# Graph attention layer with sorted scores, residual addition and layer norm

A Trainium2 kernel in raw Bass, and a series of changes to it. Each change is traced through the code, then its result is given.

The kernel computes row and column scores on the tensor engine, ranks the row scores by comparison counts and the column scores by prefix counts over groups, and uses the ranks to gather adjacency rows and to visit only the blocks where the leaky branch changes inside a block. A loop of 32 steps (`t` from 0 to 31, two halves of 16 blocks) accumulates weights in PSUM banks 0 to 3, turns them into attention on the scalar and vector engines, and adds the products into the `bt` banks 4 to 7. The result is transposed, scattered by rank into `d_b` with 16 indirect DMAs, loaded back as `Bs`, split into two fp16 parts in `B16`, and multiplied by the adjacency again. The vector engine then adds `x` and normalises each row. Five engine queues run independently, and named semaphores order every hand-over between them.

## The inputs

The reference program's inputs, by name, type and shape:

~~~text
x: float32 [2048, 128]
adj: float32 [2048, 2048]
L0_gnn_W: float32 [128, 128]
L0_gnn_a: float32 [1, 256]
~~~

## The kernel

This version passes the check below.

~~~python
import concourse.bass as bass
from concourse import mybir
from contextlib import ExitStack
import numpy as np
P = 128
W = 512
FEAT = 128
SLOPE = 0.01
EPS = 1e-5
NONE = 30000.0
TINY = 1e-18
NODES = 2048
NB = NODES // P
NS = 2 * NB - 1
BATCH = ((0, 8), (8, 16), (16, 20), (20, 24), (24, 28), (28, NS))
EARLY = 3
LOGS_AT = {0: 3, 4: 4, 8: 5}
EXPS_AT = {1: 3, 5: 4, 9: 5}
LOWS_AT = {2: 3, 6: 4, 10: 5}
CROW = 8
WEIGHTS = {n: (2 * (n - 10), 2 * (n - 10) + 1) for n in range(10, NB)}
AHEAD = 3
LRING = 3
LAG = 2
XG = 4
SUMS_AT = tuple((0,) if t == 0 else (1, 2) if t == 1 else (t + 1,) if t < NB - 1 else () for t in range(NB))
R = 128
R2 = 96
DSCALE = 8 * float(np.log(2.0))
def constants():
    q = np.arange(P)
    b = (q % 32) // NB
    cols = [np.where(b == 0, 1.0, SLOPE), np.where(b == 0, q % NB, -(q % NB)), 1.0 - b, -1.0 * b]
    rows = np.concatenate([np.arange(NB) + NB - 1.0, np.arange(NS) * 1.0, np.arange(NB) * P, np.arange(NB) * P + P - 1.0])
    cst = np.concatenate([np.stack(cols, 1), np.broadcast_to(rows, (P, rows.size))], 1).astype(np.float32)
    before = (q[:, None] < q[None, :]).astype(np.float32)
    ids = np.stack(np.broadcast_arrays(np.arange(NB)[None, :], q[:, None]), 2).astype(np.float32)
    return cst, before, ids
def graph_attention_layernorm(nc, xT, x, adjT, w, wT, a2, cst, before, ids, out):
    F32 = mybir.dt.float32
    F16 = mybir.dt.float16
    BF16 = mybir.dt.bfloat16
    I32 = mybir.dt.int32
    U32 = mybir.dt.uint32
    ALU = mybir.AluOpType
    ACT = mybir.ActivationFunctionType
    AX = mybir.AxisListType
    N = NODES
    NC = N // W
    H = N // 2
    NG = 3
    ctx = ExitStack()
    with ctx:
        def sb(name, shape, dt=F32):
            return ctx.enter_context(nc.sbuf_tensor(name, shape, dt))
        def sem(name):
            return ctx.enter_context(nc.semaphore(name))
        def dram(name, shape, dt=F32):
            return nc.dram_tensor(name, shape, dt, kind="Internal").ap()
        A = sb("A", [P, 2, NB, 2, H], F16)
        stage = sb("stage", [P, NG * H])
        rrow = sb("rrow", [P, N])
        crow = sb("crow", [P, N])
        D = sb("D", [P, 2, NS, P], F16)
        xws = sb("xws", [P, N])
        tmp = sb("tmp", [P, N])
        spare = sb("spare", [P, H])
        wgt = sb("wgt", [P, N], F16)
        sums = sb("sums", [P, N], F16)
        E = sb("E", [P, NB, R], F16)
        c99 = sb("c99", [P, NB])
        ebias = sb("ebias", [P, NB])
        zlate = sb("zlate", [P, W])
        rs = sb("rs", [P, NB])
        cs = sb("cs", [P, NB])
        ranku = sb("ranku", [P, NB], U32)
        rest = sb("rest", [P, NB])
        rest2 = sb("rest2", [P, NB])
        perm = sb("perm", [P, 2, 3, NB], U32)
        onesb = sb("onesb", [P, 1], BF16)
        rslot = sb("rslot", [P, NS])
        cstt = sb("cstt", [P, 4 + NB + NS + 2 * NB])
        ident = sb("ident", [P, P])
        a2s = sb("a2s", [P, 2])
        split = sb("split", [P, 2, NB], U32)
        sc = sb("sc", [P, 8])
        lohi = sb("lohi", [P, 2, NB], I32)
        jk = sb("jk", [P, NS], I32)
        epst = sb("epst", [P, 2])
        rstd = sb("rstd", [P, NB])
        incl = spare[:, 0:NB * NB]
        sortw = spare[:, NB * NB:2 * NB * NB]
        place = sortw[:, 0:2 * NB].rearrange("p (i b) -> p i b", i=2)
        grp = sortw[:, 2 * NB:3 * NB]
        eexp = sortw[:, 3 * NB:5 * NB].rearrange("p (i b) -> p i b", i=2)
        rank = sortw[:, 5 * NB:7 * NB].rearrange("p (i b) -> p i b", i=2)
        ccol = sortw[:, 7 * NB:8 * NB]
        rcol = sortw[:, 8 * NB:9 * NB]
        steps = spare[:, 512:512 + 2 * NS].rearrange("p (i s) -> p i s", i=2)
        t16 = spare[:, 576:576 + 4 * NB].rearrange("p (i b) -> p i b", i=4)
        stats = spare[:, 640:640 + 6 * NB].rearrange("p (b v) -> p b v", v=6)
        wbias = spare[:, 832:832 + NB]
        mv = spare[:, 768:768 + 2 * NB].rearrange("p (b v) -> p b v", v=2)
        xTs = tmp
        wTs = stage[:, N:N + FEAT]
        ws = stage[:, N + FEAT:N + 2 * FEAT]
        wa = stage[:, N + 2 * FEAT:N + 4 * FEAT].rearrange("p (i q) -> p i q", i=2)
        vals = xws[:, 0:5 * NB].bitcast(BF16).rearrange("p (i b v) -> p i b v", i=2, v=5)
        tri = xws[:, 640:640 + P]
        idt = xws[:, 768:768 + 2 * NB].rearrange("p (b v) -> p b v", v=2)
        less = xws[:, 800:864].bitcast(BF16)
        ones16 = xws[:, 864:928].bitcast(BF16)
        where = xws[:, 928:928 + NB]
        above = xws[:, 944:944 + NB]
        top = xws[:, 960:961]
        left = xws[:, 968:968 + NB]
        rowtop = xws[0:1, 384:384 + P]
        counted = [stage[:, i * H:(i + 1) * H].bitcast(BF16) for i in range(2)]
        cmp3 = xws[:, 1024:1024 + NB * NB].rearrange("p (j b) -> p j b", j=NB)
        spread = xws[:, 1536:1536 + NB * NB]
        onesr = xws[:, 1792:1792 + P]
        flags = [D[:, :, :, :].rearrange("p a s j -> p (a s j)")[:, i * N:(i + 1) * N].bitcast(BF16) for i in range(3)]
        lowhot = flags[0].rearrange("p (b j) -> p b j", b=NB)
        hot = flags[2][:, 0:NB * NB]
        hot3 = hot.rearrange("p (m j) -> p m j", m=NB)
        highhot = flags[2][:, NB * NB:2 * NB * NB].rearrange("p (b h) -> p b h", b=NB)
        moved = flags[1][:, 0:NB * 5 * NB].rearrange("p (b v h) -> p b v h", b=NB, v=5)
        ramp16 = wgt
        raw_late = [A[:, 1, b, :, :].rearrange("p a i -> p (a i)").bitcast(F32) for b in range(NB)]
        raw = raw_late + raw_late[1:] + [spare[:, :]]
        e01 = crow
        lz = [tmp[:, 0:H], tmp[:, H:N]]
        wx = stage[0:R, 0:N]
        L_t = [stage[:, i * H:(i + 1) * H] for i in range(LRING)]
        BT = rrow
        Bn = crow
        Bs = xws
        B16 = D[:, :, 0:NB, :]
        HT = rrow
        xs = stage[:, 0:N]
        y = crow[:, :].rearrange("p (b f) -> p b f", b=NB)
        d_xw = dram("d_xw", [N, FEAT])
        d_b = dram("d_b", [N, FEAT])
        ps = ctx.enter_context(nc.psum_tensor("ps", [P, 8, W], F32))
        num = [ps[:, c, :] for c in range(NC)]
        num2 = [ps[:, 2 * i:2 * i + 2, :].rearrange("p c w -> p (c w)") for i in range(2)]
        sum_bank = [2, 3, 6, 7]
        bt = [ps[:, NC + c, :] for c in range(NC)]
        names = """in_w in_x0 in_x1 in_x2 in_x3 in_ws in_c p_wa wa_sb p_row p_col r_even r_odd rcol_sb ccol_sb p_xw xw_sb xw_out
            const ramp flags flags_used flags_sum vals_r vals_c pv where hots p_place perm_r perm_c rs_ready cs_ready thr hot p_pre top p_top rowtop cmax crow_t crow_sb
            slots_ready mask_ready hi_done hi_dve lo_dve e_zero e_hi e_ready p_sums sums_hi sums_sb
            m_ready e_exp v d_z d_lz d_exp d_lo e01_ready bias_ready w_exp w_hi w_lo num_ready
            lz_ready sq_done ln_done sub_done exp_done att_ready bt_added bt_sb b_t b_sb bt0_sb b_t0 b0_sb b_out
            b_in0 b_in1 bhi_done blo_done ht ht_sb h_t x_in var std y_ready stored""".split()
        names += [f"g{i}" for i in range(NB)] + [f"xws_in{i}" for i in range(NB // XG)]
        S = {n: sem(n) for n in names}
        block = ctx.enter_context(nc.Block())
        def wait_lo(engine, n):
            engine.wait_ge(S["lo_dve"], n + 1)
        def low_part(engine, n):
            h, b = divmod(n, NB)
            return engine.tensor_tensor(A[:, h, b, 1, :], raw[n], A[:, h, b, 0, :], ALU.subtract)
        def batch(i):
            s0, s1 = BATCH[i]
            z = zlate[:, 0:(s1 - s0) * P] if i >= 2 else tmp[:, i * H:(i + 1) * H]
            return (z, [D[:, d, s0:s1, :].rearrange("p s j -> p (s j)") for d in range(2)], s1)
        @block.sync
        def _(sp):
            sp.dma_start(wTs[:, :], wT).then_inc(S["in_w"], 16)
            sp.dma_start(a2s[:, :], a2).then_inc(S["in_w"], 16)
            for c in range(NC):
                sp.dma_start(xTs[:, c * W:(c + 1) * W], xT[:, c * W:(c + 1) * W]).then_inc(S[f"in_x{c}"], 16)
            sp.dma_start(ws[:, :], w).then_inc(S["in_ws"], 16)
            sp.dma_start(tri[:, :], before).then_inc(S["in_c"], 16)
            sp.dma_start(idt[:, :, :], ids).then_inc(S["in_c"], 16)
            sp.dma_start(cstt[:, :], cst).then_inc(S["in_c"], 16)
            sp.wait_ge(S["xw_sb"], 1)
            sp.dma_start(d_xw.rearrange("(b p) f -> p b f", p=P), stage[:, 0:N].rearrange("p (b f) -> p b f", b=NB)
                         ).then_inc(S["xw_out"], 16)
            sp.wait_ge(S["bt_added"], NB * NC)
            sp.dma_start(xs.rearrange("p (b f) -> p b f", b=NB), x.rearrange("(b p) f -> p b f", p=P)).then_inc(S["x_in"], 16)
            sp.wait_ge(S["b_out"], 16 * NB)
            for g in range(2):
                sp.dma_start(Bs[:, g * N // 2:(g + 1) * N // 2].rearrange("p (b f) -> p b f", b=NB // 2),
                             d_b.rearrange("(b p) f -> p b f", p=P)[:, g * NB // 2:(g + 1) * NB // 2, :]).then_inc(S[f"b_in{g}"], 16)
            for c in range(NC):
                sp.wait_ge(S["y_ready"], c + 1)
                sp.dma_start(out.rearrange("(b p) f -> p b f", p=P)[:, 4 * c:4 * c + 4, :],
                             y[:, 4 * c:4 * c + 4, :]).then_inc(S["stored"], 16)
            sp.wait_ge(S["stored"], 16 * NC)
        @block.gpsimd
        def _(pool):
            nc.gpsimd.memset(ident[:, :], 1.0).then_inc(S["const"], 1)
            nc.gpsimd.memset(epst[:, 0:1], EPS).then_inc(S["const"], 1)
            nc.gpsimd.memset(epst[:, 1:2], TINY).then_inc(S["const"], 1)
            nc.gpsimd.memset(E[:, :, :], 0.0).then_inc(S["e_zero"], 1)
            pool.wait_ge(S["const"], 3)
            nc.gpsimd.affine_select(out=ident[:, :], in_=ident[:, :], compare_op=ALU.is_equal, fill=0.0, base=0,
                                    pattern=[[-1, P]], channel_multiplier=1).then_inc(S["const"], 1)
            nc.gpsimd.iota(ramp16[:, :], pattern=[[1, N]], base=0, channel_multiplier=0,
                           allow_small_or_imprecise_dtypes=True).then_inc(S["ramp"], 1)
            nc.gpsimd.memset(onesb[:, :], 1.0).then_inc(S["const"], 1)
            nc.gpsimd.memset(ones16[:, :], 1.0).then_inc(S["pv"], 1)
            nc.gpsimd.memset(onesr[:, :], 1.0).then_inc(S["pv"], 1)
            pool.wait_ge(S["in_c"], 48)
            nc.gpsimd.tensor_scalar(less[:, :], tri[:, :], 1.0, None, ALU.subtract).then_inc(S["pv"], 1)
            nc.gpsimd.tensor_scalar(where, idt[:, :, 0], float(P), None, ALU.mult).then_inc(S["pv"], 1)
            pool.wait_ge(S["pv"], 4)
            nc.gpsimd.tensor_tensor(where, where, idt[:, :, 1], ALU.add).then_inc(S["where"], 1)
            def values(i, col, n, done):
                nc.gpsimd.tensor_copy(vals[:, i, :, 0:2], idt[:, :, :]).then_inc(S["pv"], 1)
                nc.gpsimd.tensor_copy(vals[:, i, :, 2], col[:, :]).then_inc(S["pv"], 1)
                pool.wait_ge(S["pv"], n + 2)
                nc.gpsimd.tensor_tensor(left, col[:, :], vals[:, i, :, 2], ALU.subtract).then_inc(S["pv"], 1)
                pool.wait_ge(S["pv"], n + 3)
                nc.gpsimd.tensor_copy(vals[:, i, :, 3], left).then_inc(S["pv"], 1)
                pool.wait_ge(S["pv"], n + 4)
                nc.gpsimd.tensor_tensor(left, left, vals[:, i, :, 3], ALU.subtract).then_inc(S["pv"], 1)
                pool.wait_ge(S["pv"], n + 5)
                nc.gpsimd.tensor_copy(vals[:, i, :, 4], left).then_inc(S[done], 1)
            pool.wait_ge(S["rcol_sb"], 1)
            values(0, rcol, 4, "vals_r")
            pool.wait_ge(S["ccol_sb"], 1)
            pool.wait_ge(S["vals_r"], 1)
            values(1, ccol, 9, "vals_c")
            pool.wait_ge(S["perm_r"], 1)
            rows = adjT.rearrange("k (h i) -> (k h) i", h=2)
            def fetch(n):
                h, b = divmod(n, NB)
                if NB <= n < 2 * NB - 1:
                    wait_lo(pool, b + 1)
                nc.gpsimd.indirect_dma_start(
                    out=raw[n], out_offset=None, in_=rows,
                    in_offset=bass.IndirectOffsetOnAxis(ap=perm[:, 0, h, b:b + 1], axis=0)).then_inc(S[f"g{b}"], 16)
            for n in range(NB):
                fetch(n)
            pool.wait_ge(S["perm_c"], 1)
            pool.wait_ge(S["xw_out"], 16)
            for b in range(NB):
                if b == NB - 1:
                    pool.wait_ge(S["w_exp"], NB)
                    pool.wait_ge(S["slots_ready"], 1)
                fetch(NB + b)
                nc.gpsimd.indirect_dma_start(
                    out=xws[:, b * FEAT:(b + 1) * FEAT], out_offset=None, in_=d_xw,
                    in_offset=bass.IndirectOffsetOnAxis(ap=perm[:, 1, 2, b:b + 1], axis=0)).then_inc(S[f"xws_in{b // XG}"], 16)
            for b in range(NB):
                if b == 0:
                    pool.wait_ge(S["b0_sb"], 1)
                if b >= NB // 2 and b % 4 == 0:
                    pool.wait_ge(S["b_sb"], b // 4 - 1)
                nc.gpsimd.indirect_dma_start(
                    out=d_b, out_offset=bass.IndirectOffsetOnAxis(ap=ranku[:, b:b + 1], axis=0),
                    in_=Bn[:, b * FEAT:(b + 1) * FEAT], in_offset=None).then_inc(S["b_out"], 16)
        def transpose_back(pe, c):
            pe.wait_ge(S["ht_sb"], c + 1)
            for b in range(4 * c, 4 * c + 4):
                mm = nc.tensor.transpose(num[c][:, (b % 4) * P:(b % 4 + 1) * P], HT[:, b * P:(b + 1) * P], ident[:, :])
            mm.then_inc(S["h_t"], 1)
        @block.tensor
        def _(pe):
            pe.wait_ge(S["in_w"], 32)
            nc.tensor.matmul(bt[0][:, 0:2], wTs[:, :], a2s[:, :], start=True, stop=True).then_inc(S["p_wa"], 1)
            pe.wait_ge(S["wa_sb"], 1)
            pe.wait_ge(S["const"], 4)
            def rows_of(c):
                pe.wait_ge(S[f"in_x{c}"], 16)
                nc.tensor.matmul(num[c], wa[:, 1, :], xTs[:, c * W:(c + 1) * W], start=True, stop=True).then_inc(S["p_row"], 1)
            def columns_of_r():
                for b in range(NB):
                    if b % 4 == 0:
                        h, c = divmod(b // 4, 2)
                        pe.wait_ge(S["r_odd"] if c else S["r_even"], h + 1)
                    mm = nc.tensor.transpose(bt[3][:, 32 * b:32 * b + 32], rrow[0:32, b * P:(b + 1) * P], ident[0:32, 0:32])
                mm.then_inc(S["p_col"], 1)
            def column_of_c(b):
                return nc.tensor.matmul(bt[2][:, b:b + 1], xTs[:, b * P:(b + 1) * P], wa[:, 0, 0:1], start=True, stop=True)
            def rows_of_xw(b):
                return nc.tensor.matmul(num[b // 4][:, (b % 4) * P:(b % 4 + 1) * P], xTs[:, b * P:(b + 1) * P], ws[:, :],
                                        start=True, stop=True)
            for c in range(NC):
                rows_of(c)
            columns_of_r()
            pe.wait_ge(S["const"], 5)
            pe.wait_ge(S["in_ws"], 16)
            for b in range(NB):
                fl = flags[b % 3]
                pe.wait_ge(S["flags"], b + 1)
                for kb in range(b, NB):
                    mm = nc.tensor.matmul(bt[0][:, kb:kb + 1], fl[:, kb * P:(kb + 1) * P], onesb[:, :],
                                          start=(b == 0 and kb == 0), stop=(b == NB - 1), skip_group_check=True)
                mm.then_inc(S["flags_used"], 1)
                for k in range(2 * (b % 8), 2 * (b % 8) + 2):
                    mm = column_of_c(k) if b < 8 else rows_of_xw(k)
                if b == 7:
                    mm.then_inc(S["p_col"], 1)
            mm.then_inc(S["p_xw"], 1)
            def place_sorted(i):
                pe.wait_ge(S["hots"], i + 1)
                for b in range(NB):
                    mm = nc.tensor.matmul(bt[1][:, 0:5 * NB], lowhot[:, b, :], moved[:, b, :, :].rearrange("p v h -> p (v h)"),
                                          start=(b == 0), stop=(b == NB - 1))
                mm.then_inc(S["p_place"], 1)
            pe.wait_ge(S["top"], 1)
            nc.tensor.transpose(bt[3][0:1, 0:P], top, ident[:, :]).then_inc(S["p_top"], 1)
            pe.wait_ge(S["rowtop"], 1)
            pe.wait_ge(S["pv"], 4)
            nc.tensor.matmul(bt[2][:, NB * NB:NB * NB + 1], onesr[0:1, :], rowtop[0:1, 0:1], start=True, stop=True).then_inc(S["cmax"], 1)
            place_sorted(0)
            pe.wait_ge(S["rs_ready"], 1)
            nc.tensor.matmul(bt[0][:, 0:NB], onesr[0:1, :], rs[0:1, :], start=True, stop=True).then_inc(S["thr"], 1)
            pe.wait_ge(S["hot"], 1)
            nc.tensor.matmul(bt[2][:, 0:NB * NB], less[:, :], hot[:, :], start=True, stop=True)
            nc.tensor.matmul(bt[3][:, 0:NB * NB], ones16[:, :], hot[:, :], start=True, stop=True).then_inc(S["p_pre"], 1)
            place_sorted(1)
            pe.wait_ge(S["cs_ready"], 1)
            for b in range(NB):
                mm = nc.tensor.matmul(bt[b // 4][:, (b % 4) * P:(b % 4 + 1) * P], cs[:, b:b + 1].to_broadcast([P, P]),
                                      ident[:, :], start=True, stop=True)
            mm.then_inc(S["crow_t"], 1)
            pe.wait_ge(S["e_hi"], 6)
            pe.wait_ge(S["e_ready"], 1)
            pe.wait_ge(S["xw_sb"], 1)
            def add_sums(n):
                h, b = divmod(n, NB)
                wait_lo(pe, n)
                for c in range(2):
                    bank = sum_bank[2 * h + c]
                    nc.tensor.matmul(ps[0:R, bank, :], E[:, b, :], A[:, h, b, 0, c * W:(c + 1) * W],
                                     start=(b == 0), stop=False, skip_group_check=True)
                    mm = nc.tensor.matmul(ps[0:R2, bank, :], E[:, b, 0:R2], A[:, h, b, 1, c * W:(c + 1) * W],
                                          start=False, stop=(b == NB - 1), skip_group_check=True)
                if b == NB - 1:
                    mm.then_inc(S["p_sums"], 1)
            for n in range(NB):
                add_sums(n)
            pe.wait_ge(S["crow_sb"], 1)
            pe.wait_ge(S["w_lo"], 1)
            pe.wait_ge(S["d_lo"], 2)
            HW = W // 2
            def add_num(t):
                h, J = divmod(t, NB)
                bank = 2 * (t % 2)
                lo = pe.value_load(lohi[0:1, 0, J:J + 1], min_val=0, max_val=NB - 1)
                hi1 = pe.value_load(lohi[0:1, 1, J:J + 1], min_val=1, max_val=NB)
                if J == 0:
                    pe.wait_ge(S["sums_sb"], 2 * h + 2)
                if h == 0 and J % 4 == 1:
                    pe.wait_ge(S["d_lo"], 3 + J // 4)
                if t >= 2:
                    pe.wait_ge(S["att_ready"], t - 1)
                for c in range(2):
                    o = h * H + c * W
                    nc.tensor.matmul(num[bank + c][:, 0:HW], wgt[0:R, J * P:(J + 1) * P], sums[0:R, o:o + HW],
                                     start=True, stop=False, skip_group_check=True)
                with pe.Fori(lo, hi1) as k:
                    slot = J + (NB - 1) - k
                    for d, a in ((0, 0), (0, 1), (1, 0)):
                        for c in range(2):
                            nc.tensor.matmul(num[bank + c], D[:, d, bass.ds(slot, 1), :], A[:, h, bass.ds(k, 1), a, c * W:(c + 1) * W],
                                             start=False, stop=False, skip_group_check=True)
                for c in range(2):
                    o = h * H + c * W + HW
                    mm = nc.tensor.matmul(num[bank + c][:, HW:W], wgt[0:R, J * P:(J + 1) * P], sums[0:R, o:o + HW],
                                          start=False, stop=True, skip_group_check=True)
                mm.then_inc(S["num_ready"], 1)
            def add_bt(t):
                h, J = divmod(t, NB)
                if h == 0 and J % XG == 0:
                    pe.wait_ge(S[f"xws_in{J // XG}"], 16 * XG)
                pe.wait_ge(S["att_ready"], t + 1)
                for c in range(2):
                    nc.tensor.matmul(bt[2 * h + c], xws[:, J * FEAT:(J + 1) * FEAT], L_t[t % LRING][:, c * W:(c + 1) * W],
                                     start=(J == 0), stop=(J == NB - 1)).then_inc(S["bt_added"], 1)
            def transpose_b(c, to):
                for b in range(4 * c, 4 * c + 4):
                    mm = nc.tensor.transpose(ps[:, to, (b % 4) * P:(b % 4 + 1) * P], BT[:, b * P:(b + 1) * P], ident[:, :])
                return mm
            for t in range(2 * NB):
                add_num(t)
                if t < NB:
                    for b in SUMS_AT[t]:
                        add_sums(NB + b)
                if t >= LAG:
                    add_bt(t - LAG)
                if t == NB + LAG + 1:
                    pe.wait_ge(S["bt0_sb"], 1)
                    transpose_b(0, NC)
                    transpose_b(1, NC + 1).then_inc(S["b_t0"], 1)
            for t in range(2 * NB - LAG, 2 * NB):
                add_bt(t)
            for c in (2, 3):
                pe.wait_ge(S["bt_sb"], c - 1)
                transpose_b(c, c - 2).then_inc(S["b_t"], 1)
            for c in range(NC):
                for k in range(NB):
                    if c == 0 and k % (NB // 2) == 0:
                        pe.wait_ge(S["blo_done"], k // (NB // 2) + 1)
                    for i, (d, a) in enumerate(((0, 0), (0, 1), (1, 0))):
                        mm = nc.tensor.matmul(bt[c], B16[:, d, k, :], A[:, c // 2, k, a, c % 2 * W:(c % 2 + 1) * W],
                                              start=(k == 0 and i == 0), stop=(k == NB - 1 and i == 2))
                mm.then_inc(S["ht"], 1)
                if c:
                    transpose_back(pe, c - 1)
            transpose_back(pe, NC - 1)
        @block.scalar
        def _(act):
            nc.scalar.preload_act_table_set("natural_log_exp_and_others")
            for c in (0, 2):
                act.wait_ge(S["p_row"], c + 1)
                nc.scalar.copy(rrow[:, c * W:(c + 1) * W], num[c]).then_inc(S["r_even"], 1)
            for b in range(NB):
                act.wait_ge(S["flags"], b + 1)
                if b >= 2:
                    act.wait_ge(S["flags_sum"], b - 1)
                nc.scalar.activation(counted[b % 2][:, b * P:N], flags[b % 3][:, b * P:N], ACT.Copy, accum_out=above[:, b:b + 1]
                                     ).then_inc(S["flags_sum"], 1)
            act.wait_ge(S["p_xw"], 1)
            act.wait_ge(S["flags_sum"], NB)
            nc.scalar.copy(stage[:, 0:N], ps[:, 0:4, :].rearrange("p c w -> p (c w)")).then_inc(S["xw_sb"], 1)
            act.wait_ge(S["m_ready"], 1)
            nc.scalar.activation(eexp[:, 0, :], rs[:, :], ACT.Exp, bias=sc[:, 0:1]).then_inc(S["e_exp"], 1)
            nc.scalar.activation(eexp[:, 1, :], rs[:, :], ACT.Exp, bias=sc[:, 1:2], scale=SLOPE).then_inc(S["e_exp"], 1)
            act.wait_ge(S["e_zero"], 1)
            Ef = E[:, :, :].rearrange("p b r -> p (b r)")
            for g in range(3):
                for br in range(2):
                    o = 32 * g + NB * br
                    nc.scalar.activation(Ef[:, o:o + (R + 1) * (NB - 1) + 1:R + 1], rs[:, :], ACT.Exp, bias=sc[:, br:br + 1],
                                         scale=SLOPE if br else 1.0).then_inc(S["e_hi"], 1)
            def weights(J):
                nc.scalar.activation(wx[:, J * P:(J + 1) * P], crow[0:R, J * P:(J + 1) * P], ACT.Exp, bias=wbias[0:R, J:J + 1],
                                     scale=cstt[0:R, 0:1]).then_inc(S["w_exp"], 1)
            for n in range(NB):
                act.wait_ge(S[f"g{n}"], 16)
                nc.scalar.copy(A[:, 0, n, 0, :], raw[n]).then_inc(S["hi_done"], 1)
                if n == CROW:
                    act.wait_ge(S["crow_t"], 1)
                    nc.scalar.copy(crow[:, :], ps[:, 4:8, :].rearrange("p c w -> p (c w)")).then_inc(S["crow_sb"], 1)
                if n in WEIGHTS:
                    act.wait_ge(S["crow_sb"], 1)
                    act.wait_ge(S["xw_out"], 16)
                    act.wait_ge(S["mask_ready"], 1)
                    for J in WEIGHTS[n]:
                        weights(J)
            act.wait_ge(S["slots_ready"], 1)
            jc = nc.values_load_multi_w_load_instructions(
                jk[0:1, :], engines=[mybir.EngineType.Activation], min_val=0, max_val=(NB - 1) * P,
                skip_runtime_bounds_check_because="a multiple of 128 below N")[1]
            def den_logs(i):
                z, _, s1 = batch(i)
                if i > 2:
                    act.wait_ge(S["d_lo"], i)
                for s in range(BATCH[i][0], s1):
                    o = (s - BATCH[i][0]) * P
                    nc.scalar.activation(z[:, o:o + P], crow[:, bass.ds(jc[s], P)], ACT.Identity, bias=rslot[:, s:s + 1]
                                         ).then_inc(S["d_z"], 1)
            def den_exps(i):
                z, (hi16, _), _ = batch(i)
                act.wait_ge(S["d_lz"], i + 1)
                nc.scalar.activation(hi16, z, ACT.Exp, bias=sc[:, 5:6])
                nc.scalar.activation(z, z, ACT.Exp, bias=sc[:, 5:6]).then_inc(S["d_exp"], 1)
            den_logs(0)
            den_logs(1)
            for J in range(2 * len(WEIGHTS), NB):
                weights(J)
            den_exps(0)
            act.wait_ge(S["w_exp"], NB)
            nc.scalar.copy(wgt[0:R, :], wx).then_inc(S["w_hi"], 1)
            den_exps(1)
            def split_sums(c):
                act.wait_ge(S["p_sums"], c // 2 + 1)
                nc.scalar.copy(sums[0:R, c * W:(c + 1) * W], ps[0:R, sum_bank[c], :]).then_inc(S["sums_hi"], 1)
            def leaky_row(t):
                h, J = divmod(t, NB)
                if t >= 2:
                    act.wait_ge(S["sub_done"], t - 1)
                nc.scalar.activation(lz[t % 2], rrow[:, h * H:(h + 1) * H], ACT.Relu, bias=c99[:, J:J + 1], scale=1.0 - SLOPE
                                     ).then_inc(S["lz_ready"], 1)
            den_logs(2)
            for c in range(2):
                split_sums(c)
            den_exps(2)
            act.wait_ge(S["d_lo"], 2)
            act.wait_ge(S["bias_ready"], 2)
            leaky_row(0)
            act.wait_ge(S["w_lo"], 1)
            for t in range(2 * NB):
                h, J = divmod(t, NB)
                L = L_t[t % LRING]
                act.wait_ge(S["num_ready"], t + 1)
                if t >= LRING:
                    act.wait_ge(S["bt_added"], 2 * (t - LRING + 1))
                nc.scalar.activation(L, num2[t % 2], ACT.Square, scale=1.0 / 256).then_inc(S["sq_done"], 1)
                act.wait_ge(S["sq_done"], t + 1)
                nc.scalar.activation(L, L, ACT.Ln, bias=epst[:, 1:2]).then_inc(S["ln_done"], 1)
                if t == NB + LAG + 2:
                    act.wait_ge(S["b_t0"], 1)
                    nc.scalar.activation(Bn[:, 0:H], ps[:, NC:NC + 2, :].rearrange("p c w -> p (c w)"), ACT.Identity).then_inc(S["b0_sb"], 1)
                if t + 1 < 2 * NB:
                    leaky_row(t + 1)
                act.wait_ge(S["sub_done"], t + 1)
                nc.scalar.activation(L, L, ACT.Exp, bias=ebias[:, J:J + 1]).then_inc(S["exp_done"], 1)
                if t in LOGS_AT:
                    den_logs(LOGS_AT[t])
                if t in EXPS_AT:
                    den_exps(EXPS_AT[t])
                if t in (NB - 4, NB - 3):
                    g = t - (NB - 4)
                    act.wait_ge(S["d_z"], NS)
                    nc.scalar.activation(e01[:, g * H:(g + 1) * H], rrow[:, g * H:(g + 1) * H], ACT.Exp, bias=sc[:, 1:2], scale=SLOPE
                                         ).then_inc(S["e01_ready"], 1)
                if t == NB - 2:
                    for c in (2, 3):
                        split_sums(c)
            def b_out(c):
                act.wait_ge(S["b_t"], c - 1)
                nc.scalar.activation(Bn[:, c * W:(c + 1) * W], num[c - 2], ACT.Identity).then_inc(S["b_sb"], 1)
            for c in (2, 3):
                b_out(c)
            for g in range(2):
                act.wait_ge(S[f"b_in{g}"], 16)
                nc.scalar.copy(B16[:, 0, g * NB // 2:(g + 1) * NB // 2, :].rearrange("p b f -> p (b f)"),
                               Bs[:, g * N // 2:(g + 1) * N // 2]).then_inc(S["bhi_done"], 1)
            for c in range(NC):
                act.wait_ge(S["ht"], c + 1)
                nc.scalar.copy(HT[:, c * W:(c + 1) * W], bt[c]).then_inc(S["ht_sb"], 1)
            for c in range(NC):
                act.wait_ge(S["var"], c + 1)
                nc.scalar.activation(rstd[:, 4 * c:4 * c + 4], mv[:, 4 * c:4 * c + 4, 1], ACT.Sqrt, bias=epst[:, 0:1]
                                     ).then_inc(S["std"], 1)
        @block.vector
        def _(dve):
            chain = [0]
            def link(ins):
                chain[0] += 1
                ins.then_inc(S["v"], 1)
                dve.wait_ge(S["v"], chain[0])
            V = nc.vector
            dve.wait_ge(S["p_wa"], 1)
            V.tensor_copy(wa[:, :, :], bt[0][:, 0:2].unsqueeze(2).to_broadcast([P, 2, P])).then_inc(S["wa_sb"], 1)
            for c in (1, 3):
                dve.wait_ge(S["p_row"], c + 1)
                V.tensor_copy(rrow[:, c * W:(c + 1) * W], num[c]).then_inc(S["r_odd"], 1)
            def rank_step(b):
                if b >= 3:
                    dve.wait_ge(S["flags_used"], b - 2)
                    dve.wait_ge(S["flags_sum"], b - 2)
                fl = flags[b % 3]
                v = rcol[:, b:b + 1]
                m = (b + 1) * P
                if m < N:
                    V.tensor_scalar(fl[:, m:N], rrow[:, m:N], v, None, ALU.is_gt)
                V.scalar_tensor_tensor(fl[:, b * P:m], rrow[:, b * P:m], v, tri[:, :], ALU.is_gt, ALU.mult
                                       ).then_inc(S["flags"], 1)
            def mark_places(i, at):
                link(V.tensor_scalar(split[:, 1, :], at, P - 1, None, ALU.bitwise_and))
                link(V.tensor_scalar(split[:, 0, :], at, 7, None, ALU.logical_shift_right))
                link(V.tensor_copy(place[:, :, :], split[:, :, :]))
                link(V.tensor_tensor(highhot, place[:, 0, :].unsqueeze(2).to_broadcast([P, NB, NB]),
                                     ramp16[:, 0:NB].unsqueeze(1).to_broadcast([P, NB, NB]), ALU.is_equal))
                dve.wait_ge(S["vals_c" if i else "vals_r"], 1)
                V.tensor_tensor(moved, highhot.unsqueeze(2).to_broadcast([P, NB, 5, NB]),
                                vals[:, i, :, :].unsqueeze(3).to_broadcast([P, NB, 5, NB]), ALU.mult)
                for b in range(NB):
                    op = V.tensor_scalar(lowhot[:, b, :], ramp16[:, 0:P], place[:, 1, b:b + 1], None, ALU.is_equal)
                op.then_inc(S["hots"], 1)
            def fetch_places(i, out_col, done, ready):
                dve.wait_ge(S["p_place"], i + 1)
                s5 = bt[1][:, 0:5 * NB].rearrange("p (v b) -> p v b", v=5)
                link(V.tensor_copy(rest2[:, :], s5[:, 1, :]))
                link(V.scalar_tensor_tensor(rest[:, :], s5[:, 0, :], float(P), rest2[:, :], ALU.mult, ALU.add))
                V.tensor_scalar(perm[:, i, 0, :], rest[:, :], 2.0, None, ALU.mult)
                V.tensor_scalar(perm[:, i, 1, :], rest[:, :], 2.0, 1.0, ALU.mult, ALU.add)
                V.tensor_copy(perm[:, i, 2, :], rest[:, :]).then_inc(S[done], 1)
                link(V.tensor_copy(rest2[:, :], s5[:, 4, :]))
                link(V.tensor_tensor(rest2[:, :], s5[:, 3, :], rest2[:, :], ALU.add))
                V.tensor_tensor(out_col[:, :], s5[:, 2, :], rest2[:, :], ALU.add).then_inc(S[ready], 1)
                dve.wait_ge(S[ready], 1)
            dve.wait_ge(S["p_col"], 1)
            V.tensor_copy(rcol[:, :], bt[3][:, 0:W:W // NB]).then_inc(S["rcol_sb"], 1)
            dve.wait_ge(S["rcol_sb"], 1)
            dve.wait_ge(S["r_even"], 2)
            dve.wait_ge(S["r_odd"], 2)
            dve.wait_ge(S["in_c"], 48)
            for b in range(NB):
                rank_step(b)
            dve.wait_ge(S["p_col"], 2)
            V.tensor_copy(ccol[:, :], bt[2][:, 0:NB]).then_inc(S["ccol_sb"], 1)
            dve.wait_ge(S["ccol_sb"], 1)
            V.tensor_reduce(top, ccol[:, :], AX.X, ALU.max).then_inc(S["top"], 1)
            dve.wait_ge(S["flags_sum"], NB)
            dve.wait_ge(S["where"], 1)
            link(V.tensor_tensor(rest[:, :], where, above, ALU.add))
            dve.wait_ge(S["flags_used"], NB)
            dve.wait_ge(S["ramp"], 1)
            link(V.tensor_tensor(ranku[:, :], rest[:, :], bt[0][:, 0:NB], ALU.subtract))
            dve.wait_ge(S["p_top"], 1)
            V.tensor_reduce(rowtop[0:1, 0:1], bt[3][0:1, 0:P], AX.X, ALU.max).then_inc(S["rowtop"], 1)
            mark_places(0, ranku[:, :])
            fetch_places(0, rs, "perm_r", "rs_ready")
            dve.wait_ge(S["thr"], 1)
            link(V.tensor_copy(sc[:, 7:8], bt[0][:, 0:1]))
            link(V.tensor_scalar(sc[:, 0:1], sc[:, 7:8], -1.0, None, ALU.mult))
            V.tensor_scalar(sc[:, 1:2], sc[:, 7:8], -SLOPE, None, ALU.mult).then_inc(S["m_ready"], 1)
            dve.wait_ge(S["cmax"], 1)
            V.tensor_copy(sc[:, 2:3], bt[2][:, NB * NB:NB * NB + 1])
            link(V.tensor_tensor(cmp3, ccol[:, :].unsqueeze(2).to_broadcast([P, NB, NB]),
                                 bt[0][:, 0:NB].unsqueeze(1).to_broadcast([P, NB, NB]), ALU.add))
            link(V.tensor_scalar(cmp3, cmp3, 0.0, None, ALU.is_le))
            link(V.tensor_reduce(grp[:, :], cmp3, AX.X, ALU.add))
            link(V.tensor_scalar(grp[:, :], grp[:, :], float(NB - 1), None, ALU.min))
            V.tensor_tensor(hot3, grp[:, :].unsqueeze(1).to_broadcast([P, NB, NB]),
                            ramp16[:, 0:NB].unsqueeze(2).to_broadcast([P, NB, NB]), ALU.is_equal).then_inc(S["hot"], 1)
            dve.wait_ge(S["p_pre"], 1)
            link(V.tensor_tensor_scan(incl[:, :], onesr[:, 0:1].to_broadcast([P, NB * NB]), bt[3][:, 0:NB * NB], 0.0, ALU.mult, ALU.add))
            link(V.tensor_tensor(spread, incl[:, :], bt[2][:, 0:NB * NB], ALU.add))
            link(V.tensor_tensor(spread, spread, hot, ALU.mult))
            link(V.tensor_reduce(rank[:, 1, :], spread.rearrange("p (m j) -> p j m", m=NB), AX.X, ALU.add))
            link(V.tensor_copy(split[:, 0, :], rank[:, 1, :]))
            mark_places(1, split[:, 0, :])
            dve.wait_ge(S["e_exp"], 2)
            dve.wait_ge(S["e_hi"], 6)
            Ef = E[:, :, :].rearrange("p b r -> p (b r)")
            for br in range(2):
                o = NB * br
                i = V.tensor_tensor(Ef[:, R2 + o:R2 + o + (R + 1) * (NB - 1) + 1:R + 1], eexp[:, br, :],
                                    Ef[:, o:o + (R + 1) * (NB - 1) + 1:R + 1], ALU.subtract)
            i.then_inc(S["e_ready"], 1)
            def staircase():
                rmax = sc[:, 7:8]
                link(V.tensor_tensor(sc[:, 2:3], rmax, sc[:, 2:3], ALU.add))
                link(V.scalar_tensor_tensor(sc[:, 3:4], sc[:, 2:3], SLOPE, sc[:, 2:3], ALU.mult, ALU.max))
                link(V.tensor_scalar(sc[:, 4:5], sc[:, 3:4], -1.0, None, ALU.mult))
                link(V.tensor_scalar(sc[:, 5:6], sc[:, 3:4], -1.0, DSCALE, ALU.mult, ALU.add))
                link(V.scalar_tensor_tensor(sc[:, 6:7], rmax, cstt[:, 0:1], sc[:, 5:6], ALU.mult, ALU.add))
                jk3 = tmp[:, 0:NB * NB].rearrange("p (j k) -> p j k", j=NB)
                upto = incl[:, NB - 1:NB * NB:NB]
                for o in range(2):
                    at = cstt[:, 4 + NB + NS + o * NB:4 + NB + NS + (o + 1) * NB]
                    link(V.tensor_tensor(jk3, upto.unsqueeze(1).to_broadcast([P, NB, NB]), at.unsqueeze(2).to_broadcast([P, NB, NB]), ALU.is_le))
                    link(V.tensor_reduce(t16[:, 1 - o, :], jk3, AX.X, ALU.add))
                lo, hi = t16[:, 0, :], t16[:, 1, :]
                link(V.tensor_scalar(lo, lo, -1.0, float(NB - 1), ALU.mult, ALU.add))
                link(V.tensor_scalar(hi, hi, -1.0, float(NB - 1), ALU.mult, ALU.add))
                link(V.tensor_copy(lohi[:, 0, :], lo))
                link(V.tensor_scalar(lohi[:, 1, :], hi, 1.0, None, ALU.add))
                link(V.tensor_scalar(t16[:, 2, :], lo, cstt[:, 2:3], None, ALU.mult))
                link(V.scalar_tensor_tensor(t16[:, 2, :], hi, cstt[:, 3:4], t16[:, 2, :], ALU.mult, ALU.add))
                link(V.tensor_scalar(t16[:, 2, :], t16[:, 2, :], cstt[:, 1:2], None, ALU.is_le))
                link(V.tensor_tensor(sc[:, 7:8], sc[:, 4:5], sc[:, 1:2], ALU.subtract))
                V.scalar_tensor_tensor(wbias, t16[:, 2, :], -NONE, sc[:, 6:7].to_broadcast([P, NB]), ALU.mult, ALU.add
                                       ).then_inc(S["mask_ready"], 1)
                dve.wait_ge(S["mask_ready"], 1)
            def staircase_slots():
                lo = t16[:, 0, :]
                link(V.tensor_tensor(t16[:, 2, :], cstt[:, 4:4 + NB], lo, ALU.subtract))
                s3 = tmp[:, 0:NS * NB].rearrange("p (s j) -> p s j", s=NS)
                ramp = cstt[:, 4 + NB:4 + NB + NS]
                link(V.tensor_tensor(s3, t16[:, 2, :].unsqueeze(1).to_broadcast([P, NS, NB]),
                                     ramp.unsqueeze(2).to_broadcast([P, NS, NB]), ALU.is_lt))
                link(V.tensor_reduce(steps[:, 0, :], s3, AX.X, ALU.add))
                link(V.tensor_scalar(steps[:, 0, :], steps[:, 0, :], float(NB - 1), None, ALU.min))
                link(V.tensor_tensor(steps[:, 1, :], steps[:, 0, :], ramp, ALU.subtract))
                link(V.tensor_scalar(steps[:, 1, :], steps[:, 1, :], float(NB - 1), 0.0, ALU.add, ALU.max))
                link(V.tensor_scalar(steps[:, 1, :], steps[:, 1, :], float(NB - 1), None, ALU.min))
                link(V.tensor_scalar(jk[:, :], steps[:, 0, :], float(P), None, ALU.mult))
                link(V.tensor_tensor(s3, steps[:, 1, :].unsqueeze(2).to_broadcast([P, NS, NB]),
                                     ramp[:, 0:NB].unsqueeze(1).to_broadcast([P, NS, NB]), ALU.is_equal))
                link(V.tensor_tensor(s3, s3, rs[:, :].unsqueeze(1).to_broadcast([P, NS, NB]), ALU.mult))
                V.tensor_reduce(rslot[:, :], s3, AX.X, ALU.add).then_inc(S["slots_ready"], 1)
            def leaky_relu(i):
                z, _, s1 = batch(i)
                dve.wait_ge(S["d_z"], s1)
                V.scalar_tensor_tensor(z, z, SLOPE, z, ALU.mult, ALU.max).then_inc(S["d_lz"], 1)
            def den_halves(i):
                z, (hi16, lo16), _ = batch(i)
                dve.wait_ge(S["d_exp"], i + 1)
                V.tensor_tensor(lo16, z, hi16, ALU.subtract).then_inc(S["d_lo"], 1)
            def residual(n):
                if n < NB:
                    dve.wait_ge(S["hi_done"], n + 1)
                else:
                    dve.wait_ge(S["hi_dve"], n - NB + 1)
                low_part(V, n).then_inc(S["lo_dve"], 1)
            def high_part(b):
                dve.wait_ge(S[f"g{b}"], 32)
                wait_lo(dve, NB + b - 1)
                V.tensor_copy(A[:, 1, b, 0, :], raw[NB + b]).then_inc(S["hi_dve"], 1)
            fetch_places(1, cs, "perm_c", "cs_ready")
            staircase()
            staircase_slots()
            for n in range(8):
                residual(n)
            leaky_relu(0)
            residual(8)
            residual(9)
            leaky_relu(1)
            residual(10)
            residual(11)
            den_halves(0)
            dve.wait_ge(S["w_hi"], 1)
            V.tensor_tensor(wgt[64:R2, :], wx[64:R2, :], wgt[64:R2, :], ALU.subtract).then_inc(S["w_lo"], 1)
            residual(12)
            residual(13)
            den_halves(1)
            residual(14)
            residual(15)
            leaky_relu(2)
            V.tensor_scalar(c99[:, :], cs[:, :], 1.0 - SLOPE, None, ALU.mult).then_inc(S["bias_ready"], 1)
            V.tensor_scalar(ebias[:, :], cs[:, :], SLOPE, sc[:, 7:8], ALU.mult, ALU.add).then_inc(S["bias_ready"], 1)
            def split_sums(c):
                dve.wait_ge(S["sums_hi"], c + 1)
                V.tensor_tensor(sums[32:64, c * W:(c + 1) * W], ps[32:64, sum_bank[c], :], sums[32:64, c * W:(c + 1) * W],
                                ALU.subtract).then_inc(S["sums_sb"], 1)
            for c in range(2):
                split_sums(c)
            den_halves(2)
            for b in range(AHEAD):
                high_part(b)
                residual(NB + b)
            for t in range(2 * NB):
                h, J = divmod(t, NB)
                L = L_t[t % LRING]
                dve.wait_ge(S["lz_ready"], t + 1)
                dve.wait_ge(S["ln_done"], t + 1)
                V.tensor_tensor(L, lz[t % 2], L, ALU.subtract).then_inc(S["sub_done"], 1)
                if h == 0 and 1 <= J and AHEAD + J - 1 < NB:
                    residual(NB + AHEAD + J - 1)
                dve.wait_ge(S["exp_done"], t + 1)
                V.scalar_tensor_tensor(L, num2[t % 2], 1.0 / 256, L, ALU.mult, ALU.mult).then_inc(S["att_ready"], 1)
                if t in LOGS_AT:
                    leaky_relu(LOGS_AT[t])
                if t == NB + LAG:
                    dve.wait_ge(S["bt_added"], 2 * NB)
                    dve.wait_ge(S["e01_ready"], 2)
                    V.tensor_tensor(BT[:, 0:H], ps[:, NC:NC + 2, :].rearrange("p c w -> p (c w)"), e01[:, 0:H], ALU.mult
                                    ).then_inc(S["bt0_sb"], 1)
                if t in LOWS_AT:
                    den_halves(LOWS_AT[t])
                if h == 0 and AHEAD + J < NB:
                    high_part(AHEAD + J)
                if t == NB - 2:
                    for c in (2, 3):
                        split_sums(c)
            for c in (2, 3):
                dve.wait_ge(S["bt_added"], 2 * (2 * NB - 1) + c - 1)
                V.tensor_tensor(BT[:, c * W:(c + 1) * W], bt[c], e01[:, c * W:(c + 1) * W], ALU.mult).then_inc(S["bt_sb"], 1)
            for g in range(2):
                dve.wait_ge(S["bhi_done"], g + 1)
                gb = slice(g * NB // 2, (g + 1) * NB // 2)
                V.tensor_tensor(B16[:, 1, gb, :].rearrange("p b f -> p (b f)"), Bs[:, g * N // 2:(g + 1) * N // 2],
                                B16[:, 0, gb, :].rearrange("p b f -> p (b f)"), ALU.subtract).then_inc(S["blo_done"], 1)
            dve.wait_ge(S["x_in"], 16)
            dve.wait_ge(S["b_out"], 16 * NB)
            for c in range(NC):
                dve.wait_ge(S["h_t"], c + 1)
                blocks = range(4 * c, 4 * c + 4)
                yc = y[:, 4 * c:4 * c + 4, :].rearrange("p b f -> p (b f)")
                link(V.tensor_tensor(yc, xs[:, c * W:(c + 1) * W], num[c], ALU.add))
                for b in blocks:
                    i = V.bn_stats(stats[:, b, :], y[:, b, :])
                link(i)
                for b in blocks:
                    i = V.bn_aggr(mv[:, b, :], stats[:, b, :])
                i.then_inc(S["var"], 1)
                dve.wait_ge(S["std"], c + 1)
                link(V.reciprocal(rstd[:, 4 * c:4 * c + 4], rstd[:, 4 * c:4 * c + 4]))
                for b in blocks:
                    i = V.tensor_scalar(y[:, b, :], y[:, b, :], mv[:, b, 0:1], rstd[:, b:b + 1], ALU.subtract, ALU.mult)
                i.then_inc(S["y_ready"], 1)
def kernel(x, adj, L0_gnn_W, L0_gnn_a):
    import concourse.bacc as bacc
    from concourse.bass_utils import run_bass_kernel_spmd
    x, w, a = np.asarray(x), np.asarray(L0_gnn_W), np.asarray(L0_gnn_a)
    cst, before, ids = constants()
    arrays = {
        "xT": np.ascontiguousarray(x.T),
        "x": np.ascontiguousarray(x),
        "adjT": np.ascontiguousarray(np.asarray(adj).T),
        "w": np.ascontiguousarray(w),
        "wT": np.ascontiguousarray(w.T),
        "a2": np.ascontiguousarray(a.reshape(2, FEAT).T),
        "cst": np.ascontiguousarray(cst),
        "before": before,
        "ids": np.ascontiguousarray(ids),
    }
    nc = bacc.Bacc("TRN2", target_bir_lowering=False, num_devices=1)
    args = [nc.dram_tensor(n, v.shape, mybir.dt.from_np(v.dtype), kind="ExternalInput").ap() for n, v in arrays.items()]
    args.append(nc.dram_tensor("out", x.shape, mybir.dt.float32, kind="ExternalOutput").ap())
    graph_attention_layernorm(nc, *args)
    r = run_bass_kernel_spmd(nc, [arrays], core_ids=[0])
    return r.results[0]["out"]
~~~

## The check

Each version is built for the chip and then run in the instruction-level simulator with its race detector on. The run must end, and the outputs must be finite and agree with the reference within bounds. A version can fail by a data race (a PSUM bank conflict among them), a semaphore race, a deadlock, NaN or inf, wrong values, a read of memory that it has not written, or a refusal by the build. The simulator fills memory that was never written with NaN and refuses most reads of bytes that still belong to an earlier tile.

## Change 1, to the kernel above

~~~diff
--- before.py
+++ after.py
@@ -146,7 +146,7 @@
         num2 = [ps[:, 2 * i:2 * i + 2, :].rearrange("p c w -> p (c w)") for i in range(2)]
         sum_bank = [2, 3, 6, 7]
         bt = [ps[:, NC + c, :] for c in range(NC)]
-        names = """in_w in_x0 in_x1 in_x2 in_x3 in_ws in_c p_wa wa_sb p_row p_col r_even r_odd rcol_sb ccol_sb p_xw xw_sb xw_out
+        names = """warm_sb b_late in_w in_x0 in_x1 in_x2 in_x3 in_ws in_c p_wa wa_sb p_row p_col r_even r_odd rcol_sb ccol_sb p_xw xw_sb xw_out
             const ramp flags flags_used flags_sum vals_r vals_c pv where hots p_place perm_r perm_c rs_ready cs_ready thr hot p_pre top p_top rowtop cmax crow_t crow_sb
             slots_ready mask_ready hi_done hi_dve lo_dve e_zero e_hi e_ready p_sums sums_hi sums_sb
             m_ready e_exp v d_z d_lz d_exp d_lo e01_ready bias_ready w_exp w_hi w_lo num_ready
@@ -179,7 +179,8 @@
                          ).then_inc(S["xw_out"], 16)
             sp.wait_ge(S["bt_added"], NB * NC)
             sp.dma_start(xs.rearrange("p (b f) -> p b f", b=NB), x.rearrange("(b p) f -> p b f", p=P)).then_inc(S["x_in"], 16)
-            sp.wait_ge(S["b_out"], 16 * NB)
+            sp.wait_ge(S["b_out"], 16 * (NB - 2))
+            sp.wait_ge(S["b_late"], 32)
             for g in range(2):
                 sp.dma_start(Bs[:, g * N // 2:(g + 1) * N // 2].rearrange("p (b f) -> p b f", b=NB // 2),
                              d_b.rearrange("(b p) f -> p b f", p=P)[:, g * NB // 2:(g + 1) * NB // 2, :]).then_inc(S[f"b_in{g}"], 16)
@@ -251,7 +252,7 @@
                     pool.wait_ge(S["b_sb"], b // 4 - 1)
                 nc.gpsimd.indirect_dma_start(
                     out=d_b, out_offset=bass.IndirectOffsetOnAxis(ap=ranku[:, b:b + 1], axis=0),
-                    in_=Bn[:, b * FEAT:(b + 1) * FEAT], in_offset=None).then_inc(S["b_out"], 16)
+                    in_=Bn[:, b * FEAT:(b + 1) * FEAT], in_offset=None).then_inc(S["b_out" if b < NB - 2 else "b_late"], 16)
         def transpose_back(pe, c):
             pe.wait_ge(S["ht_sb"], c + 1)
             for b in range(4 * c, 4 * c + 4):
@@ -259,8 +260,14 @@
             mm.then_inc(S["h_t"], 1)
         @block.tensor
         def _(pe):
+            def keep_warm(count, bank, n=W):
+                for _ in range(count):
+                    nc.tensor.matmul(ps[:, bank, 0:n], sums[:, 0:P], sums[:, 0:n], start=True, stop=True)
+            pe.wait_ge(S["warm_sb"], 1)
+            keep_warm(4, 0)
             pe.wait_ge(S["in_w"], 32)
             nc.tensor.matmul(bt[0][:, 0:2], wTs[:, :], a2s[:, :], start=True, stop=True).then_inc(S["p_wa"], 1)
+            keep_warm(3, 5)
             pe.wait_ge(S["wa_sb"], 1)
             pe.wait_ge(S["const"], 4)
             def rows_of(c):
@@ -306,12 +313,15 @@
             pe.wait_ge(S["rowtop"], 1)
             pe.wait_ge(S["pv"], 4)
             nc.tensor.matmul(bt[2][:, NB * NB:NB * NB + 1], onesr[0:1, :], rowtop[0:1, 0:1], start=True, stop=True).then_inc(S["cmax"], 1)
+            keep_warm(12, 6, 256)
             place_sorted(0)
             pe.wait_ge(S["rs_ready"], 1)
             nc.tensor.matmul(bt[0][:, 0:NB], onesr[0:1, :], rs[0:1, :], start=True, stop=True).then_inc(S["thr"], 1)
             pe.wait_ge(S["hot"], 1)
             nc.tensor.matmul(bt[2][:, 0:NB * NB], less[:, :], hot[:, :], start=True, stop=True)
             nc.tensor.matmul(bt[3][:, 0:NB * NB], ones16[:, :], hot[:, :], start=True, stop=True).then_inc(S["p_pre"], 1)
+            pe.wait_ge(S["xw_sb"], 1)
+            keep_warm(18, 0)
             place_sorted(1)
             pe.wait_ge(S["cs_ready"], 1)
             for b in range(NB):
@@ -392,6 +402,8 @@
             for c in (2, 3):
                 pe.wait_ge(S["bt_sb"], c - 1)
                 transpose_b(c, c - 2).then_inc(S["b_t"], 1)
+            pe.wait_ge(S["b_out"], 16 * (NB - 2))
+            keep_warm(16, 2)
             for c in range(NC):
                 for k in range(NB):
                     if c == 0 and k % (NB // 2) == 0:
@@ -537,6 +549,7 @@
                 ins.then_inc(S["v"], 1)
                 dve.wait_ge(S["v"], chain[0])
             V = nc.vector
+            V.memset(sums[:, 0:W], 0.0).then_inc(S["warm_sb"], 1)
             dve.wait_ge(S["p_wa"], 1)
             V.tensor_copy(wa[:, :, :], bt[0][:, 0:2].unsqueeze(2).to_broadcast([P, 2, P])).then_inc(S["wa_sb"], 1)
             for c in (1, 3):
@@ -752,7 +765,8 @@
                 V.tensor_tensor(B16[:, 1, gb, :].rearrange("p b f -> p (b f)"), Bs[:, g * N // 2:(g + 1) * N // 2],
                                 B16[:, 0, gb, :].rearrange("p b f -> p (b f)"), ALU.subtract).then_inc(S["blo_done"], 1)
             dve.wait_ge(S["x_in"], 16)
-            dve.wait_ge(S["b_out"], 16 * NB)
+            dve.wait_ge(S["b_out"], 16 * (NB - 2))
+            dve.wait_ge(S["b_late"], 32)
             for c in range(NC):
                 dve.wait_ge(S["h_t"], c + 1)
                 blocks = range(4 * c, 4 * c + 4)
~~~

The change adds dummy `keep_warm` matmuls over `sums`, which is zeroed at the start, at several points of the tensor queue, and moves the last two scatters into `d_b` onto a new semaphore, `b_late`. Two things are to be checked: whether every bank that `keep_warm` writes holds no value still to be read, and whether each wait on `b_out` and `b_late` names a count that only completed scatters can reach.

`keep_warm(4, 0)` and `keep_warm(3, 5)` write banks 0 and 5 before any result lies there, and their operand `sums[:, 0:W]` is the vector memset counted by `warm_sb`. Ahead of `keep_warm(12, 6, 256)` the queue waits for `rowtop`, which follows the vector copy of `ccol` out of bank 6. The `cmax` value sits in column 256, outside the 256 columns written, and the Trainium skill's page "PSUM — Partial Sum Buffer" states that a starting matmul clears bits, not data. `keep_warm(18, 0)` waits for `xw_sb`, the copy of banks 0 to 3. Before `keep_warm(16, 2)`, `add_bt(31)` has waited for `att_ready` at 32, behind the last reads of `num2[1]`. No live value is overwritten.

Scatters 0 to 13 add 16 each to `b_out`, so 224 is its whole total; scatters 14 and 15 bring `b_late` to 32, its whole total. The sync and vector queues wait for both. The scatters need `b0_sb` and `b_sb`, which come from transposes issued before the tensor queue's wait, so each count is reached, and only by landed scatters.

Verdict: it passes the check.

Result: the version passed the check.

## Change 2, on top of change 1

~~~diff
--- before.py
+++ after.py
@@ -146,7 +146,7 @@
         num2 = [ps[:, 2 * i:2 * i + 2, :].rearrange("p c w -> p (c w)") for i in range(2)]
         sum_bank = [2, 3, 6, 7]
         bt = [ps[:, NC + c, :] for c in range(NC)]
-        names = """warm_sb b_late in_w in_x0 in_x1 in_x2 in_x3 in_ws in_c p_wa wa_sb p_row p_col r_even r_odd rcol_sb ccol_sb p_xw xw_sb xw_out
+        names = """warm_sb in_w in_x0 in_x1 in_x2 in_x3 in_ws in_c p_wa wa_sb p_row p_col r_even r_odd rcol_sb ccol_sb p_xw xw_sb xw_out
             const ramp flags flags_used flags_sum vals_r vals_c pv where hots p_place perm_r perm_c rs_ready cs_ready thr hot p_pre top p_top rowtop cmax crow_t crow_sb
             slots_ready mask_ready hi_done hi_dve lo_dve e_zero e_hi e_ready p_sums sums_hi sums_sb
             m_ready e_exp v d_z d_lz d_exp d_lo e01_ready bias_ready w_exp w_hi w_lo num_ready
@@ -179,8 +179,7 @@
                          ).then_inc(S["xw_out"], 16)
             sp.wait_ge(S["bt_added"], NB * NC)
             sp.dma_start(xs.rearrange("p (b f) -> p b f", b=NB), x.rearrange("(b p) f -> p b f", p=P)).then_inc(S["x_in"], 16)
-            sp.wait_ge(S["b_out"], 16 * (NB - 2))
-            sp.wait_ge(S["b_late"], 32)
+            sp.wait_ge(S["b_out"], 16 * NB)
             for g in range(2):
                 sp.dma_start(Bs[:, g * N // 2:(g + 1) * N // 2].rearrange("p (b f) -> p b f", b=NB // 2),
                              d_b.rearrange("(b p) f -> p b f", p=P)[:, g * NB // 2:(g + 1) * NB // 2, :]).then_inc(S[f"b_in{g}"], 16)
@@ -252,7 +251,7 @@
                     pool.wait_ge(S["b_sb"], b // 4 - 1)
                 nc.gpsimd.indirect_dma_start(
                     out=d_b, out_offset=bass.IndirectOffsetOnAxis(ap=ranku[:, b:b + 1], axis=0),
-                    in_=Bn[:, b * FEAT:(b + 1) * FEAT], in_offset=None).then_inc(S["b_out" if b < NB - 2 else "b_late"], 16)
+                    in_=Bn[:, b * FEAT:(b + 1) * FEAT], in_offset=None).then_inc(S["b_out"], 16)
         def transpose_back(pe, c):
             pe.wait_ge(S["ht_sb"], c + 1)
             for b in range(4 * c, 4 * c + 4):
@@ -402,8 +401,6 @@
             for c in (2, 3):
                 pe.wait_ge(S["bt_sb"], c - 1)
                 transpose_b(c, c - 2).then_inc(S["b_t"], 1)
-            pe.wait_ge(S["b_out"], 16 * (NB - 2))
-            keep_warm(16, 2)
             for c in range(NC):
                 for k in range(NB):
                     if c == 0 and k % (NB // 2) == 0:
@@ -765,8 +762,7 @@
                 V.tensor_tensor(B16[:, 1, gb, :].rearrange("p b f -> p (b f)"), Bs[:, g * N // 2:(g + 1) * N // 2],
                                 B16[:, 0, gb, :].rearrange("p b f -> p (b f)"), ALU.subtract).then_inc(S["blo_done"], 1)
             dve.wait_ge(S["x_in"], 16)
-            dve.wait_ge(S["b_out"], 16 * (NB - 2))
-            dve.wait_ge(S["b_late"], 32)
+            dve.wait_ge(S["b_out"], 16 * NB)
             for c in range(NC):
                 dve.wait_ge(S["h_t"], c + 1)
                 blocks = range(4 * c, 4 * c + 4)
~~~

The change drops `b_late`, counts all `NB` scatters on `b_out` again with full waits in the sync and vector queues, and removes the tensor queue's `b_out` wait with its 16 dummy matmuls. Two things are to be checked: whether `16 * NB` on `b_out` stands for every scatter having landed, and whether the final `bt[c]` matmuls are ordered behind their inputs and earlier bank readers without the removed wait.

The Pool loop issues 16 scatters, each with `.then_inc(S["b_out"], 16)`, so the semaphore ends at 256. The sync and vector queues wait for `16 * NB`, also 256, which needs every single increment. The sync queue loads `Bs` from `d_b` after that wait, and the vector queue writes `y`, which shares `crow` with the scatter source `Bn`, after its own. Neither can run beside a scatter.

The final matmuls wait for `blo_done` at 1 before `k` = 0 and at 2 before `k` = 8. The vector queue increments it after waiting for `bhi_done` and writing `B16[:, 1, gb, :]`; the scalar copy into `B16[:, 0, ...]` carries `bhi_done`. Both halves are therefore present. Banks 4 and 5 were last read by the scalar copy into `Bn[:, 0:H]` at `t` = 20, whose `b0_sb` gates scatter 0, hence `b_out`, `b_in0`, `bhi_done` and `blo_done`. Banks 6 and 7 were last read into `BT`, and the tensor queue waits for `bt_sb` at 1 and 2 before `transpose_b` for `c` = 2 and 3. Inputs and banks are both ordered by waits that remain.

Verdict: it passes the check.

Result: the version passed the check.

## Change 3, on top of change 2

~~~diff
--- before.py
+++ after.py
@@ -401,6 +401,8 @@
             for c in (2, 3):
                 pe.wait_ge(S["bt_sb"], c - 1)
                 transpose_b(c, c - 2).then_inc(S["b_t"], 1)
+            pe.wait_ge(S["b_out"], 16 * (NB - 2))
+            keep_warm(16, 2)
             for c in range(NC):
                 for k in range(NB):
                     if c == 0 and k % (NB // 2) == 0:
~~~

The change adds a tensor-queue wait for `b_out` at `16 * (NB - 2)` and 16 dummy matmuls into bank 2 before the final matmuls. Two things are to be checked: whether bank 2 has no pending reader when `keep_warm(16, 2)` writes it, and whether that count on `b_out`, which all `NB` scatters increment, has one definite meaning when the wait passes.

Bank 2 belongs to `num2[1]`, last filled for `t` = 31. The scalar Square and the vector multiply that read it precede `att_ready` at 32, and `add_bt(31)` waits for that value earlier in the tensor queue. The transposes for `c` = 2 and 3 go to banks 0 and 1, which are the banks that `b_out(c)` reads as `num[c - 2]`. `keep_warm(16, 2)` overwrites nothing live.

All 16 scatters carry `.then_inc(S["b_out"], 16)`, so the semaphore climbs to 256, and the new wait asks for 224. The scatter loop waits for `b0_sb` at `b` = 0 and for `b_sb` at `b` = 8 and 12; these count source data, and scatters 12 to 15 are issued together. The Trainium skill's page "DMA: Bandwidth & Descriptors" says that DMAs in flight on one semaphore can fill each other's count. Scatters 0 to 13 give 224, and so do scatters 2 to 15, so the tensor queue's wait has two meanings and is a semaphore race. On a chip no real matmul relies on it, since `blo_done` still guards those; the rule alone is broken.

Verdict: it fails with a semaphore race.

Result: the version failed with a semaphore race.

~~~text
SemaphoreRace: PE (I-3407) waits for semaphore $180 b_out >= 224, which can be met by Pool (I-285) (incremented it to 16), Pool (I-288) (incremented it to 32), Pool (I-291) (incremented it to 48), Pool (I-294) (incremented it to 64), Pool (I-297) (incremented it to 80), Pool (I-300) (incremented it to 96), Pool (I-303) (incremented it to 112), Pool (I-306) (incremented it to 128), Pool (I-310) (incremented it to 144), Pool (I-313) (incremented it to 160), Pool (I-316) (incremented it to 176), Pool (I-319) (incremented it to 192), Pool (I-323) (incremented it to 208), Pool (I-326) (incremented it to 224) and also by Pool (I-291) (incremented it to 48), Pool (I-294) (incremented it to 64), Pool (I-297) (incremented it to 80), Pool (I-300) (incremented it to 96), Pool (I-303) (incremented it to 112), Pool (I-306) (incremented it to 128), Pool (I-310) (incremented it to 144), Pool (I-313) (incremented it to 160), Pool (I-316) (incremented it to 176), Pool (I-319) (incremented it to 192), Pool (I-323) (incremented it to 208), Pool (I-326) (incremented it to 224), Pool (I-329) (incremented it to 240), Pool (I-332) (incremented it to 256): on hardware the wait may pass after either.
~~~

## Change 4, on top of change 2

~~~diff
--- before.py
+++ after.py
@@ -146,7 +146,7 @@
         num2 = [ps[:, 2 * i:2 * i + 2, :].rearrange("p c w -> p (c w)") for i in range(2)]
         sum_bank = [2, 3, 6, 7]
         bt = [ps[:, NC + c, :] for c in range(NC)]
-        names = """warm_sb in_w in_x0 in_x1 in_x2 in_x3 in_ws in_c p_wa wa_sb p_row p_col r_even r_odd rcol_sb ccol_sb p_xw xw_sb xw_out
+        names = """warm_sb b_late in_w in_x0 in_x1 in_x2 in_x3 in_ws in_c p_wa wa_sb p_row p_col r_even r_odd rcol_sb ccol_sb p_xw xw_sb xw_out
             const ramp flags flags_used flags_sum vals_r vals_c pv where hots p_place perm_r perm_c rs_ready cs_ready thr hot p_pre top p_top rowtop cmax crow_t crow_sb
             slots_ready mask_ready hi_done hi_dve lo_dve e_zero e_hi e_ready p_sums sums_hi sums_sb
             m_ready e_exp v d_z d_lz d_exp d_lo e01_ready bias_ready w_exp w_hi w_lo num_ready
@@ -401,6 +401,8 @@
             for c in (2, 3):
                 pe.wait_ge(S["bt_sb"], c - 1)
                 transpose_b(c, c - 2).then_inc(S["b_t"], 1)
+            pe.wait_ge(S["b_out"], 16 * (NB - 2))
+            keep_warm(16, 2)
             for c in range(NC):
                 for k in range(NB):
                     if c == 0 and k % (NB // 2) == 0:
~~~

The change declares a semaphore `b_late` and adds a tensor-queue wait for `b_out` at `16 * (NB - 2)`, followed by 16 dummy matmuls into bank 2. Two things are to be checked: whether that threshold can be reached only by a definite set of finished scatters, given which semaphore each scatter increments, and whether the last readers of bank 2 are done before `keep_warm(16, 2)` writes it.

`b_late` appears only in `names`; the scatter still ends in `.then_inc(S["b_out"], 16)` for every `b` from 0 to 15. `b_out` therefore collects 256, the value the sync and vector queues wait for, while the tensor queue's new wait asks for 16 times 14, or 224. Fourteen completed scatters make that sum whichever two are missing. The Pool queue waits for `b_sb` at 2 before scatter 12 and then issues 12, 13, 14 and 15, and its waits in the loop count transposed data in `Bn`, not landings. Issue order does not fix completion order, so scatters 14 and 15 can supply the 32 increments that scatters 0 and 1 still owe. The wait on `b_out` in the tensor queue is a semaphore race.

Bank 2 was last read at `t` = 31 through `num2[1]`, and `add_bt(31)` has waited for `att_ready` at 32, so `keep_warm(16, 2)` destroys nothing. Because no real matmul relies on this wait and `blo_done` gates the real ones, a chip would compute the same output. The detector's rule is nevertheless broken at this wait.

Verdict: it fails with a semaphore race.

Result: the version failed with a semaphore race.

~~~text
SemaphoreRace: PE (I-3407) waits for semaphore $181 b_out >= 224, which can be met by Pool (I-285) (incremented it to 16), Pool (I-288) (incremented it to 32), Pool (I-291) (incremented it to 48), Pool (I-294) (incremented it to 64), Pool (I-297) (incremented it to 80), Pool (I-300) (incremented it to 96), Pool (I-303) (incremented it to 112), Pool (I-306) (incremented it to 128), Pool (I-310) (incremented it to 144), Pool (I-313) (incremented it to 160), Pool (I-316) (incremented it to 176), Pool (I-319) (incremented it to 192), Pool (I-323) (incremented it to 208), Pool (I-326) (incremented it to 224) and also by Pool (I-291) (incremented it to 48), Pool (I-294) (incremented it to 64), Pool (I-297) (incremented it to 80), Pool (I-300) (incremented it to 96), Pool (I-303) (incremented it to 112), Pool (I-306) (incremented it to 128), Pool (I-310) (incremented it to 144), Pool (I-313) (incremented it to 160), Pool (I-316) (incremented it to 176), Pool (I-319) (incremented it to 192), Pool (I-323) (incremented it to 208), Pool (I-326) (incremented it to 224), Pool (I-329) (incremented it to 240), Pool (I-332) (incremented it to 256): on hardware the wait may pass after either.
~~~
